# A change to a kernel

A Trainium2 kernel in raw Bass. Each change is traced through the code before it is run; then its result is given, and at the end why.

## The inputs

From the reference program:

~~~python
kernel_name = 'mk_prb_d1_jaxref_r4_6a2564'
_drawn_inputs = setup_inputs
def setup_inputs(seed: int=0):
    np.random.seed(seed)
    _w = jnp.asarray
    def _L0_attn_setup():
        import jax, jax.numpy as jnp
        import numpy as np
        B, T, D = (2, 512, 256)
        H, W = (16, 64)
        HD = D // H
        key = jax.random.key(seed)
        ks = jax.random.split(key, 5)
        s = 0.02
        return {'x': jax.random.normal(ks[0], (B, T, D), dtype=jnp.float32), 'Wqkv': jax.random.normal(ks[1], (3 * D, D), dtype=jnp.float32) * s, 'bqkv': jax.random.normal(ks[2], (3 * D,), dtype=jnp.float32) * s, 'Wo': jax.random.normal(ks[3], (D, D), dtype=jnp.float32) * s, 'bo': jax.random.normal(ks[4], (D,), dtype=jnp.float32) * s}
    _L0_attn_in = _L0_attn_setup()
    def _L0_ffn_setup():
        import jax, jax.numpy as jnp
        import numpy as np
        DIM = 256
        HIDDEN = 768
        SCALE = 1.0 / 127.0
        def _dequant(w_int, dtype):
            return w_int.astype(dtype) * jnp.asarray(SCALE, dtype)
        key = jax.random.key(seed)
        k_x, k_g, k_u, k_d = jax.random.split(key, 4)
        x = jax.random.normal(k_x, (4, 512, DIM), dtype=jnp.float32)
        w_gate = jax.random.randint(k_g, (HIDDEN, DIM), -127, 128, dtype=jnp.int32)
        w_up = jax.random.randint(k_u, (HIDDEN, DIM), -127, 128, dtype=jnp.int32)
        w_down = jax.random.randint(k_d, (DIM, HIDDEN), -127, 128, dtype=jnp.int32)
        return {'x': x, 'w_gate': w_gate, 'w_up': w_up, 'w_down': w_down}
    _L0_ffn_in = _L0_ffn_setup()
    _d = {'L0_attn_x': _L0_attn_in['x'], 'L0_attn_Wqkv': _L0_attn_in['Wqkv'], 'L0_attn_bqkv': _L0_attn_in['bqkv'], 'L0_attn_Wo': _L0_attn_in['Wo'], 'L0_attn_bo': _L0_attn_in['bo'], 'L0_ffn_w_gate': _L0_ffn_in['w_gate'], 'L0_ffn_w_up': _L0_ffn_in['w_up'], 'L0_ffn_w_down': _L0_ffn_in['w_down']}
    _x0 = _d['L0_attn_x']
    _d['L0_attn_x'] = jax.random.normal(jax.random.fold_in(jax.random.key(seed), 1), (1, 4096, 256), dtype=_x0.dtype)
    del _x0
    return _d
def setup_inputs(seed=0):
    import zlib
    import numpy as np
    out = dict(_drawn_inputs(seed))
    spreads = {}
    factors = {'L0_attn_Wqkv': 64.0, 'L0_attn_bqkv': 64.0, 'L0_attn_Wo': 64.0, 'L0_attn_bo': 64.0}
    for name, (base, spread) in spreads.items():
        noise = np.random.default_rng([zlib.crc32(name.encode()), seed]).standard_normal(out[name].shape)
        drawn = base * np.exp(spread * noise) if base else spread * noise
        out[name] = jnp.asarray(drawn.astype(out[name].dtype))
    for name, factor in factors.items():
        out[name] = (out[name] * factor).astype(out[name].dtype)
    return out
~~~

## The kernel

This version passes the check below. Parts that the changes do not touch are left out, as marked.

~~~python
from contextlib import ExitStack
import numpy as np
import concourse.bass as bass
from concourse import mybir
ALU = mybir.AluOpType
ACT = mybir.ActivationFunctionType
AX = mybir.AxisListType
F32 = mybir.dt.float32
F32R = mybir.dt.float32r
BF16 = mybir.dt.bfloat16
I32 = mybir.dt.int32
P = 128
T, D, HID = 4096, 256, 768
H, HD, W = 16, 16, 64
CH = 256
NC = T // CH
TPC = CH // P
KT = D // P
HT = HID // P
NQ = 4
QH = H // NQ
ROWS = 6 * HD + 1
VALID = 6 * HD
AUG = 112
SELR = W + 3 * H
NEG = -1.0e38
EPS = 1e-5
QSCALE = 1.0 / float(np.sqrt(HD))
WSCALE = 1.0 / 127.0
VW = HD + 1
PRODUCTS = ((0, 0), (0, 1), (1, 0), (1, 1), (0, 2), (2, 0))
WQKV, WO, WG = 0, KT * 6, KT * 6 + KT * 2
WU = WG + KT * HT
WD = WU + KT * HT
NBLK = WD + HT * 2
# ... lines 36 to 45 left out
    sel = np.zeros((SELR, H, P), np.float32)
    sel[:W] = mask[:, None, :]
    for part in range(3):
        for g in range(H):
            sel[W + part * H + g, g, :] = 1.0
    left = np.zeros((P, W), np.float32)
# ... lines 52 to 56 left out
        "mask4": np.tile(mask[:, None, :], (1, QH, 1)).astype(bf),
# ... lines 58 to 60 left out
def layer_program(nc, x, Wqkv, bqkv, Wo, bo, w_gate, w_up, w_down,
# ... lines 62 to 67 left out
    scratch = nc.dram_tensor("qk_parts_dram", (2, 2, P, 3, 2, CH), BF16, kind="Internal").ap()
    with ExitStack() as ctx:
        def sb(name, shape, dt):
            return ctx.enter_context(nc.sbuf_tensor(name, shape, dt))
        def sem(name):
            return ctx.enter_context(nc.semaphore(name))
# ... lines 74 to 76 left out
        ps_t = [bank(f"ps_t{i}") for i in range(2)]
        ps_y = [bank(f"ps_y{i}") for i in range(2)]
        ps_d = [bank(f"ps_d{i}") for i in range(2)]
        identity = sb("identity", [P, P], F32)
        identity_b = sb("identity_b", [P, P], BF16)
        pair_eye = sb("pair_eye", [W, P], BF16)
        mask_quad = sb("mask_quad", [W, QH * P], BF16)
        mask_sel = sb("mask_sel", [SELR, H, P], BF16)
        minus_half = sb("minus_half", [P, TPC], F32)
        eps = sb("eps", [P, TPC], F32)
        one = sb("one", [P, H], F32)
        minus_one = sb("minus_one", [P, H], F32)
# ... lines 89 to 92 left out
        w_hi = sb("w_hi", [P, NBLK, P], F32R)
        w_lo = sb("w_lo", [P, NBLK, P], F32R)
        raw_qkv = sb("raw_qkv", [P, 6, D], F32)
        raw_o = sb("raw_o", [P, 2, D], F32)
        raw_i = sb("raw_i", [P, 3, HT * D], I32)
        raw_f = raw_i[:].bitcast(F32)
# ... lines 99 to 106 left out
        xT_hi = sb("xT_hi", [P, 2, KT, CH], F32R)
        xT_lo = sb("xT_lo", [P, 2, KT, CH], F32R)
        x_bo = sb("x_bo", [P, 2, TPC, D], F32)
        qk_f = sb("qk_f", [P, 2, 2 * CH], F32)
        qk_parts = sb("qk_parts", [P, 2, 3, 2 * CH], BF16)
        v_f = sb("v_f", [P, TPC * D], F32)
        v_win = sb("v_win", [P, 2, TPC, 2, 2, H, VW], BF16)
        q_aug = [sb(f"q_aug{i}", [AUG, H // 2, 2, CH], BF16) for i in range(2)]
        k_aug = [sb(f"k_aug{i}", [AUG, H // 2, 2, W + CH], BF16) for i in range(2)]
        row_max = sb("row_max", [P, 2, H], F32)
        neg_max = sb("neg_max", [P, H], F32)
# ... lines 118 to 136 stand in the diff
        s_bq = sem("s_bq")
        s_int = sem("s_int")
# ... lines 139 to 144 stand in the diff
        s_ln = sem("s_ln")
        s_xn = sem("s_xn")
        s_xT = sem("s_xT")
# ... lines 148 to 151 left out
        s_qkf = sem("s_qkf")
# ... lines 153 to 156 left out
        s_vf = sem("s_vf")
# ... lines 158 to 162 left out
        s_vwin = sem("s_vwin")
# ... lines 164 to 166 left out
        s_mT = sem("s_mT")
        s_mrow = sem("s_mrow")
# ... lines 169 to 177 left out
        s_gt = sem("s_gt")
        s_hf = sem("s_hf")
        s_hhi = sem("s_hhi")
        s_hlo = sem("s_hlo")
        s_yT = sem("s_yT")
        s_yhi = sem("s_yhi")
        s_ylo = sem("s_ylo")
# ... lines 185 to 192 stand in the diff
                eng.wait_ge(s, count)
        def value(eng, count):
            if isinstance(count, int):
# ... lines 196 to 199 left out
        def sweep(eng, step):
            step(0, 0)
            step(1, 1)
            with eng.Fori(1, NC // 2 - 1) as i:
                step(2 * i, 0)
                step(2 * i + 1, 1)
            step(NC - 2, 0)
            step(NC - 1, 1)
        def is_last(c, n=1):
# ... lines 209 to 232 stand in the diff
                c1, t1 = value(sp, c + 1), value(sp, 8 * (c - 1))
                vw, qa, ka = (value(sp, n * c - m) for n, m in ((VA, 0), (QA, 0), (KA, 16)))
                split1, split2, st = value(sp, 2 * c + 1), value(sp, 2 * c + 2), value(sp, 16 * (c + 1))
                wait(sp, s_pv, t1)
                sp.wait_ge(s_vhi, c1)
                sp.wait_ge(s_vlo, c1)
                wait(sp, s_vwin, vw)
                sp.dma_start(v_win[W:P, b, :, :, 0], v_win[0:W, b, :, :, 1]).then_inc(s_vwin, 16)
# ... lines 241 to 254 left out
                for which in range(2):
                    sp.wait_ge(s_store[which], st)
                    for n, parts in enumerate(PRODUCTS):
                        rows = slice(HD * n, HD * n + HD)
                        src = scratch[b, which, :, parts[which]].rearrange("(h d) m t -> d h m t", d=HD)
# ... lines 260 to 265 left out
            def step(c, b):
                c0, c1 = value(sp, c), value(sp, c + 1)
                if not is_last(c, 2):
                    sp.wait_ge(s_xbo, c1)
                    sp.wait_ge(s_xn, c1)
                    sp.dma_start(x_in[:, b], x_c[c + 2]).then_inc(s_xin[b], 16)
                if not is_last(c):
                    lay_out(c + 1, 1 - b)
                if not is_first(c):
                    sp.wait_ge(s_res, c0)
                    sp.dma_start(out_c[c - 1], out_rows[:, 1 - b].rearrange("p (j d) -> p j d", j=TPC)) \
                        .then_inc(s_done[1 - b], 16)
            lay_out(0, 0)
            sweep(sp, step)
            sp.wait_ge(s_res, NC)
            sp.dma_start(out_c[NC - 1], out_rows[:, 1].rearrange("p (j d) -> p j d", j=TPC)).then_inc(s_done[1], 16)
            sp.wait_ge(s_done[0], 16 * (NC // 2))
            sp.wait_ge(s_done[1], 16 * (NC // 2))
# ... lines 284 to 293 stand in the diff
                    src = raw_f[:, n].rearrange("p (o d) -> p o d", o=HT)
# ... lines 295 to 312 stand in the diff
                    for j in range(TPC):
                        mm = pe.transpose(ps_d[0][:, k * CH + j * P:k * CH + (j + 1) * P],
                                          xn[:, j, k * P:(k + 1) * P], identity[:])
                mm.then_inc(s_xT, 1)
            def project(c, b, q_or_k):
# ... lines 318 to 324 stand in the diff
                for j in range(TPC):
# ... lines 326 to 332 stand in the diff
            def transpose_y(c):
                pe.wait_ge(s_y, 4 * (c + 1))
                for k in range(KT):
                    for j in range(TPC):
# ... lines 337 to 343 stand in the diff
                pe.wait_ge(s_hlo, HT * (c + 1))
                for j in range(TPC):
                    dst = ps_d[1][:, j * D:(j + 1) * D]
                    for k in range(KT):
                        tok = slice(k * CH + j * P, k * CH + (j + 1) * P)
                        blk = WO + k * 2
                        dense(dst, yT_hi[:, tok], yT_lo[:, tok],
                              w_hi[:, blk:blk + 2].rearrange("p a n -> p (a n)"),
                              w_lo[:, blk:blk + 2].rearrange("p a n -> p (a n)"), k == 0, False)
# ... lines 353 to 368 stand in the diff
                wait(pe, s_max, n - 1)
                pe.matmul(ps_s[u % 2][:], pair_eye[:], mask_quad[:], start=True, stop=False, skip_group_check=True)
                for i in range(QH):
                    g = QH * u + i
                    for half in range(2):
                        tok = j * P + half * W
                        mm = pe.matmul(ps_s[u % 2][half * W:(half + 1) * W, i * P:(i + 1) * P],
                                       q_aug[b][0:ROWS, g // 2, g % 2, tok:tok + W],
# ... lines 377 to 385 stand in the diff
                for i in range(QH):
                    g = QH * u + i
                    pe.matmul(ps_t[u % 2][:, i * P:(i + 1) * P], mask_sel[:, g], max_rows[:, j],
                              start=True, stop=False, skip_group_check=True)
                    for half in range(2):
                        tok = j * P + half * W
                        mm = pe.matmul(ps_t[u % 2][:, i * P + half * W:i * P + (half + 1) * W],
# ... lines 393 to 396 left out
            def weighted_v(t, j, b, u):
                n = NQ * t + u
                pe.wait_ge(s_phi, n + 1)
                pe.wait_ge(s_plo, n + 1)
                wait(pe, s_y, 2 * t - 1 + u // 2)
                dst = ps_y[u // 2]
                for i in range(QH):
                    g = QH * u + i
                    col = (g % 8) * 2 * VW
                    o = dst[:, col:col + 2 * VW].rearrange("p (a v) -> p a v", a=2)
                    hi, lo = p_hi[:, u % 2, i * P:(i + 1) * P], p_lo[:, u % 2, i * P:(i + 1) * P]
                    v_hi, v_lo = v_win[:, b, j, 0, :, head_of(g)], v_win[:, b, j, 1, :, head_of(g)]
                    pe.matmul(o, hi, v_hi, start=True, stop=False, skip_group_check=True)
# ... lines 410 to 444 stand in the diff
                        if ahead:
                            scores_by_query(t + 1, na, nbuf, u)
# ... lines 447 to 471 stand in the diff
            project(0, 0, 0)
# ... lines 473 to 490 stand in the diff
                act.wait_ge(s_ln, 4 * (c + 1))
                wait(act, s_xT, c)
                for j in range(TPC):
                    ins = act.activation(xn[:, j], x_in[:, b, j], ACT.Identity, scale=rstd[:, j:j + 1], bias=shift[:, j:j + 1])
                ins.then_inc(s_xn, 1)
            def x_high(c, b):
                act.wait_ge(s_xT, c + 1)
                wait(act, s_gu, HT * (c - 1))
                act.activation(xT_hi[:, b].rearrange("p k t -> p (k t)"), ps_d[0][:], ACT.Copy).then_inc(s_xhi, 1)
            def qk_out(c):
                for which in range(2):
                    act.wait_ge(s_proj, 3 * c + which + 1)
# ... lines 503 to 509 stand in the diff
                wait(act, s_out, c)
                act.activation(yT_hi[:], ps_d[1][:], ACT.Copy).then_inc(s_yhi, 1)
            def exponentials(t, u):
                n = NQ * t + u
                act.wait_ge(s_t, n + 1)
                wait(act, s_plo, n - 1)
                act.activation(p_f[:, u % 2], ps_t[u % 2][:], ACT.Exp).then_inc(s_exp, 1)
                act.wait_ge(s_exp, n + 1)
                wait(act, s_pv, n - 1)
                act.activation(p_hi[:, u % 2], p_f[:, u % 2], ACT.Copy).then_inc(s_phi, 1)
# ... lines 520 to 563 stand in the diff
            y_high(NC - 1)
        @block.vector
        def _(dve):
            def f32(ap):
                return ap.bitcast(F32)
            def moments(c, b):
                dve.wait_ge(s_xin[b], 16 * ((c - b) // 2 + 1) if isinstance(c, int) else 8 * (c - b) + 16)
# ... lines 571 to 574 left out
            def mean_and_variance(c):
                for j in range(TPC):
                    ins = dve.bn_aggr(meanvar[:, j], stats[:, j])
                ins.then_inc(s_mv, 1)
            def x_low(c, b):
                dve.wait_ge(s_xhi, c + 1)
                dve.tensor_tensor(xT_lo[:, b].rearrange("p k t -> p (k t)"), ps_d[0][:],
                                  f32(xT_hi[:, b].rearrange("p k t -> p (k t)")), ALU.subtract).then_inc(s_xlo, 1)
            def qk_high(c):
                for which in range(2):
                    dve.wait_ge(s_qkf, 4 * c + 2 * which + 2)
                    wait(dve, s_store[which], 16 * c)
                    dve.tensor_copy(qk_parts[:, which, 0], qk_f[:, which]).then_inc(s_qkhi, 1)
            def qk_middle(c):
                for which in range(2):
                    dve.wait_ge(s_qkr, 2 * c + which + 1)
# ... lines 591 to 598 stand in the diff
                wait(dve, s_vwin, VA * c)
                dve.tensor_copy(v_win[:, b, :, 0, 1, :, 0:HD], v_f[:].rearrange("p (j h d) -> p j h d", j=TPC, h=H)).then_inc(s_vhi, 1)
            def y_low(c):
                dve.wait_ge(s_yhi, c + 1)
                dve.tensor_tensor(yT_lo[:], ps_d[1][:], f32(yT_hi[:]), ALU.subtract).then_inc(s_ylo, 1)
            def residual(c, b):
                dve.wait_ge(s_out, c + 1)
                dve.wait_ge(s_xbo, c + 1)
                wait(dve, s_done[b], 16 * ((c - b) // 2) if isinstance(c, int) else 8 * (c - b))
                dve.tensor_tensor(out_rows[:, b], ps_d[1][:], x_bo[:, b].rearrange("p j d -> p (j d)"), ALU.add).then_inc(s_res, 1)
            def maxima(t, j, u):
                n = NQ * t + u
                dve.wait_ge(s_s, n + 1)
                if u == 0:
                    wait(dve, s_nm, 5 * (t - 1))
                dve.tensor_reduce(row_max[:, j, QH * u:QH * u + QH], ps_s[u % 2][:].rearrange("p (h s) -> p h s", h=QH),
                                  AX.X, ALU.max).then_inc(s_max, 1)
            def p_low(t, u):
                n = NQ * t + u
                dve.wait_ge(s_phi, n + 1)
# ... lines 619 to 636 stand in the diff
                    rows = slice(half * W, (half + 1) * W)
                    ins = dve.reciprocal(recip[rows, n8].rearrange("p (h m) -> p h m", m=2), v[rows, :, :, half, HD])
                ins.then_inc(s_rec, 1)
                dve.wait_ge(s_rec, 2 * t + n8 + 1)
                for half in range(2):
                    rows = slice(half * W, (half + 1) * W)
                    dst = y[rows, j].rearrange("p (m h d) -> p h m d", m=2, h=8)[:, 4 * n8:4 * n8 + 4]
                    r = recip[rows, n8].rearrange("p (h m a) -> p h m a", m=2, a=1).to_broadcast([W, 4, 2, HD])
                    ins = dve.tensor_tensor(dst, v[rows, :, :, half, 0:HD], r, ALU.mult)
                ins.then_inc(s_y, 1)
# ... lines 647 to 660 stand in the diff
                        if not (is_last(c) and j == 1):
                            maxima(t + 1, 1 - j, u)
                        p_low(t, u)
# ... lines 664 to 701 stand in the diff
        def _(pool):
            def scale_and_shift(c, b):
                pool.wait_ge(s_mv, c + 1)
                wait(pool, s_xn, c)
                pool.tensor_tensor(var_eps[:], meanvar[:, :, 1], eps[:], ALU.add).then_inc(s_ln, 1)
                pool.tensor_tensor(neg_mean[:], meanvar[:, :, 0], minus_one[:, 0:TPC], ALU.mult).then_inc(s_ln, 1)
                pool.wait_ge(s_ln, 4 * c + 2)
# ... lines 709 to 711 left out
            def split(c, b):
                for which in range(2):
                    pool.wait_ge(s_qkhi, 2 * c + which + 1)
                    pool.tensor_tensor(qk_f[:, which], qk_f[:, which], qk_parts[:, which, 0], ALU.subtract).then_inc(s_qkr, 1)
                for which in range(2):
                    pool.wait_ge(s_qkmid, 2 * c + which + 1)
                    pool.tensor_tensor(qk_parts[:, which, 2], qk_f[:, which], qk_parts[:, which, 1], ALU.subtract).then_inc(s_qklo, 1)
                pool.wait_ge(s_vhi, c + 1)
                pool.tensor_tensor(v_win[:, b, :, 1, 1, :, 0:HD], v_f[:].rearrange("p (j h d) -> p j h d", j=TPC, h=H),
                                   v_win[:, b, :, 0, 1, :, 0:HD], ALU.subtract).then_inc(s_vlo, 1)
            def add_bo(c, b):
                pool.wait_ge(s_xin[b], 16 * ((c - b) // 2 + 1) if isinstance(c, int) else 8 * (c - b) + 16)
                wait(pool, s_res, c - 1)
                pool.tensor_tensor(x_bo[:, b], x_in[:, b],
                                   bo_rows[:].rearrange("p (a n) -> p a n", a=1).to_broadcast([P, TPC, D]), ALU.add).then_inc(s_xbo, 1)
            def max_parts(t, j):
# ... lines 728 to 732 left out
                pool.tensor_tensor(parts[0], row_max[:, j], minus_one[:], ALU.mult).then_inc(s_nm, 1)
                pool.wait_ge(s_nm, base + 2)
                pool.tensor_tensor(neg_max_rest[:], neg_max[:], parts[0], ALU.subtract).then_inc(s_nm, 1)
                pool.wait_ge(s_nm, base + 3)
                pool.tensor_tensor(parts[1], neg_max_rest[:], one[:], ALU.mult).then_inc(s_nm, 1)
                pool.wait_ge(s_nm, base + 4)
                pool.tensor_tensor(parts[2], neg_max_rest[:], parts[1], ALU.subtract).then_inc(s_nm, 1)
            def step(c, b):
                if not is_last(c):
                    split(c + 1, 1 - b)
                    add_bo(c + 1, 1 - b)
                for j in range(TPC):
                    if not (is_last(c) and j == 1):
# ... lines 746 to 762 stand in the diff
_INS = ["L0_attn_x", "L0_attn_Wqkv", "L0_attn_bqkv", "L0_attn_Wo", "L0_attn_bo",
        "L0_ffn_w_gate", "L0_ffn_w_up", "L0_ffn_w_down"]
# ... lines 765 to 777 left out
~~~

## The check

Each version is built for the chip and then run in the instruction-level simulator with its race detector on. The run must end, and the outputs must be finite and agree with the reference within bounds. A version can fail by a data race, a semaphore race, a deadlock, NaN or inf, wrong values, a read of memory that it has not written, or a refusal by the build. The simulator fills memory that was never written with NaN and refuses most reads of bytes that still belong to an earlier tile.

## Change 1, to the kernel above

~~~diff
--- before.py
+++ after.py
@@ -118,19 +118,31 @@
         neg_max_rest = sb("neg_max_rest", [P, H], F32)
         max_cols = sb("max_cols", [P, SELR], BF16)
         max_rows = sb("max_rows", [SELR, 2, P], BF16)
-        p_f = sb("p_f", [P, 2, 512], F32)
+        p_f = raw_f[:, 0, 0:1024].rearrange("p (b n) -> p b n", b=2)
         p_hi = sb("p_hi", [P, 2, 512], BF16)
         p_lo = sb("p_lo", [P, 2, 512], BF16)
         recip = sb("recip", [P, 2, QH * 2], F32)
         y = sb("y", [P, TPC, D], F32)
         tanh_g = sb("tanh_g", [P, 2, CH], F32)
-        gate_t = sb("gate_t", [P, 2, CH], F32)
         h_f = sb("h_f", [P, 2, CH], F32)
-        h_hi = sb("h_hi", [P, HT, CH], F32R)
-        h_lo = sb("h_lo", [P, HT, CH], F32R)
+        h_hi = sb("h_hi", [P, 2, HT, CH], F32R)
+        h_lo = sb("h_lo", [P, 2, HT, CH], F32R)
         yT_hi = sb("yT_hi", [P, KT * CH], F32R)
         yT_lo = sb("yT_lo", [P, KT * CH], F32R)
         out_rows = sb("out_rows", [P, 2, TPC * D], F32)
+        rest_ends = sb("rest_ends", [P, 2], F32)
+        rest_squares = sb("rest_squares", [P, 2], F32)
+        rest_sum = sb("rest_sum", [P, 1], F32)
+        ones_col = sb("ones_col", [P, 1], F32)
+        rest_total = sb("rest_total", [1, 1], F32)
+        first_fills = [(one[:], 1.0), (minus_one[:], -1.0), (eps[:], EPS), (minus_half[:], -0.5), (ones_col[:], 1.0)]
+        fills = [(k_aug[b][VALID:AUG], 0.0) for b in range(2)]
+        fills += [(k_aug[0][0:VALID, :, :, 0:W], 0.0), (k_aug[0][VALID:ROWS, :, :, 0:W], NEG)]
+        fills += [(q_aug[b][VALID:ROWS], 1.0) for b in range(2)]
+        fills += [(v_win[W:P, 1, 1, :, 1, :, 0:HD], 0.0)]
+        fills += [(v_win[:, b, j, part, :, :, HD:VW], (1.0, 0.0)[part]) for part in range(2) for b in range(2) for j in range(TPC)]
+        NSET = len(first_fills) + len(fills)
+        s_ident = sem("s_ident")
         s_const = sem("s_const")
         s_raw = [sem(f"s_raw{i}") for i in range(5)]
         s_set = sem("s_set")
@@ -139,6 +151,8 @@
         s_wT = sem("s_wT")
         s_whi = sem("s_whi")
         s_wlo = sem("s_wlo")
+        s_rest = sem("s_rest")
+        s_restps = sem("s_restps")
         s_xin = [sem(f"s_xin{i}") for i in range(2)]
         s_stats = sem("s_stats")
         s_mv = sem("s_mv")
@@ -185,8 +199,7 @@
         s_out = sem("s_out")
         s_res = sem("s_res")
         s_done = [sem(f"s_done{i}") for i in range(2)]
-        NCONST = 9
-        NSET = 16
+        NCONST = 8
         QA, KA, VA = 16 * 6, 16 * 13, 16 * 3
         def wait(eng, s, count):
             if not isinstance(count, int) or count > 0:
@@ -209,24 +222,31 @@
             return isinstance(c, int) and c >= NC - n
         def is_first(c):
             return isinstance(c, int) and c == 0
+        def weight_bank(n):
+            return n % 2 if n < 3 else (n + 1) % 2
+        def hidden_bank(m):
+            return m % 2 if m < 3 else (m + 1) % 2
+        def maxima_bank(t, j):
+            return 0 if isinstance(t, int) and t == 0 else 1 - j
         block = ctx.enter_context(nc.Block())
         @block.sync
         def _(sp):
-            for i, (dst, src) in enumerate(((identity, ident), (identity_b, identb), (pair_eye, pair))):
-                sp.dma_start(dst[:], src).then_inc(s_const, 16)
             sp.dma_start(x_in[:, 0], x_c[0]).then_inc(s_xin[0], 16)
+            sp.dma_start(identity[:], ident).then_inc(s_ident, 16)
             sp.dma_start(raw_qkv[:], Wqkv.rearrange("(o p) d -> p o d", p=P)).then_inc(s_raw[0], 16)
-            sp.dma_start(raw_o[:], Wo.rearrange("(o p) d -> p o d", p=P)).then_inc(s_raw[1], 16)
-            for n, w in enumerate((w_gate, w_up, w_down)):
-                sp.dma_start(raw_i[:, n].rearrange("p (o d) -> p o d", d=w.shape[1]),
-                             w.rearrange("(o p) d -> p o d", p=P)).then_inc(s_raw[2 + n], 16)
-            sp.dma_start(mask_quad[:].rearrange("r (h s) -> r h s", h=QH), mask4).then_inc(s_const, 16)
-            sp.dma_start(mask_sel[:], sel).then_inc(s_const, 16)
-            sp.dma_start(max_cols[:, 0:W], left).then_inc(s_const, 16)
             with nc.allow_non_contiguous_dma(reason="biases, once"):
                 sp.dma_start(bqk[:], bq_cols).then_inc(s_const, 16)
             sp.dma_start(bv[:], bv_row.partition_broadcast(P)).then_inc(s_const, 16)
             sp.dma_start(bo_rows[:], bo_row.partition_broadcast(P)).then_inc(s_const, 16)
+            sp.dma_start(identity_b[:], identb).then_inc(s_const, 16)
+            sp.dma_start(pair_eye[:], pair).then_inc(s_const, 16)
+            sp.dma_start(mask_quad[:].rearrange("r (h s) -> r h s", h=QH), mask4).then_inc(s_const, 16)
+            sp.dma_start(mask_sel[:], sel).then_inc(s_const, 16)
+            sp.dma_start(max_cols[:, 0:W], left).then_inc(s_const, 16)
+            for n, w in enumerate((w_gate, w_up, w_down)):
+                sp.dma_start(raw_i[:, n].rearrange("p (o d) -> p o d", d=w.shape[1]),
+                             w.rearrange("(o p) d -> p o d", p=P)).then_inc(s_raw[2 + n], 16)
+            sp.dma_start(raw_o[:], Wo.rearrange("(o p) d -> p o d", p=P)).then_inc(s_raw[1], 16)
             sp.dma_start(x_in[:, 1], x_c[1]).then_inc(s_xin[1], 16)
             def lay_out(c, b):
                 prev = 1 - b
@@ -284,10 +304,13 @@
         @block.tensor
         def _(pe):
             def dense(dst, stat_hi, stat_lo, mov_hi, mov_lo, first, last):
-                pe.matmul(dst, stat_hi, mov_hi, start=first, stop=False, skip_group_check=True)
-                pe.matmul(dst, stat_lo, mov_hi, start=False, stop=False, skip_group_check=True)
-                return pe.matmul(dst, stat_hi, mov_lo, start=False, stop=last, skip_group_check=True)
-            def weights():
+                pairs = [(stat_hi, mov_hi), (stat_lo, mov_hi), (stat_hi, mov_lo)]
+                pairs = [(a, m) for a, m in pairs if a is not None and m is not None]
+                for n, (a, m) in enumerate(pairs):
+                    mm = pe.matmul(dst, a, m, start=first and n == 0, stop=last and n == len(pairs) - 1,
+                                   skip_group_check=True)
+                return mm
+            def weight_blocks():
                 blocks = [(raw_qkv[:, o, k * P:(k + 1) * P], 0) for k in range(KT) for o in range(6)]
                 blocks += [(raw_o[:, o, k * P:(k + 1) * P], 1) for k in range(KT) for o in range(2)]
                 for n in range(2):
@@ -295,18 +318,17 @@
                     blocks += [(src[:, o, k * P:(k + 1) * P], 2 + n) for k in range(KT) for o in range(HT)]
                 src = raw_f[:, 2].rearrange("p (o d) -> p o d", o=2)
                 blocks += [(src[:, o, k * P:(k + 1) * P], 4) for k in range(HT) for o in range(2)]
-                pe.wait_ge(s_const, 16 * NCONST)
-                for n in range(NBLK // 4):
-                    if n >= 2:
-                        pe.wait_ge(s_wlo, n - 1)
-                    for i in range(4):
-                        src, come = blocks[4 * n + i]
-                        if come < 2:
-                            pe.wait_ge(s_raw[come], 16)
-                        else:
-                            pe.wait_ge(s_int, come - 1)
-                        mm = pe.transpose(ps_d[n % 2][:, i * P:(i + 1) * P], src, identity[:])
-                    mm.then_inc(s_wT, 1)
+                return blocks
+            blocks = weight_blocks()
+            def transpose_weights(n):
+                for i in range(4):
+                    src, come = blocks[4 * n + i]
+                    if come < 2:
+                        pe.wait_ge(s_raw[come], 16)
+                    else:
+                        pe.wait_ge(s_int, come - 1)
+                    mm = pe.transpose(ps_d[weight_bank(n)][:, i * P:(i + 1) * P], src, identity[:])
+                mm.then_inc(s_wT, 1)
             def transpose_x(c):
                 pe.wait_ge(s_xn, c + 1)
                 for k in range(KT):
@@ -318,7 +340,7 @@
                 for m in range(2):
                     for k in range(KT):
                         blk = WQKV + k * 6 + 2 * q_or_k + m
-                        mm = dense(ps_d[q_or_k][:, m * CH:(m + 1) * CH], w_hi[:, blk], w_lo[:, blk],
+                        mm = dense(ps_d[1 - q_or_k][:, m * CH:(m + 1) * CH], w_hi[:, blk], w_lo[:, blk],
                                    xT_hi[:, b, k], xT_lo[:, b, k], k == 0, k == KT - 1)
                 mm.then_inc(s_proj, 1)
             def project_v(c, b):
@@ -326,7 +348,7 @@
                     for k in range(KT):
                         blk = WQKV + k * 6 + 4
                         tok = slice(j * P, (j + 1) * P)
-                        mm = dense(ps_d[0][:, j * D:(j + 1) * D], xT_hi[:, b, k, tok], xT_lo[:, b, k, tok],
+                        mm = dense(ps_d[1][:, j * D:(j + 1) * D], xT_hi[:, b, k, tok], xT_lo[:, b, k, tok],
                                    w_hi[:, blk:blk + 2].rearrange("p a n -> p (a n)"),
                                    w_lo[:, blk:blk + 2].rearrange("p a n -> p (a n)"), k == 0, k == KT - 1)
                 mm.then_inc(s_proj, 1)
@@ -337,7 +359,7 @@
                         mm = pe.transpose(ps_d[1][:, k * CH + j * P:k * CH + (j + 1) * P],
                                           y[:, j, k * P:(k + 1) * P], identity[:])
                 mm.then_inc(s_yT, 1)
-            def output(c):
+            def output(c, b, exact):
                 pe.wait_ge(s_yhi, c + 1)
                 pe.wait_ge(s_ylo, c + 1)
                 pe.wait_ge(s_hhi, HT * (c + 1))
@@ -353,16 +375,18 @@
                     for k in range(HT):
                         blk = WD + k * 2
                         tok = slice(j * P, (j + 1) * P)
-                        mm = dense(dst, h_hi[:, k, tok], h_lo[:, k, tok],
+                        mm = dense(dst, h_hi[:, b, k, tok], h_lo[:, b, k, tok],
                                    w_hi[:, blk:blk + 2].rearrange("p a n -> p (a n)"),
-                                   w_lo[:, blk:blk + 2].rearrange("p a n -> p (a n)"), False, k == HT - 1)
+                                   None if exact else w_lo[:, blk:blk + 2].rearrange("p a n -> p (a n)"),
+                                   False, k == HT - 1)
                 mm.then_inc(s_out, 1)
-            def gate_up(c, b, m):
+            def gate_up(c, b, m, exact):
                 for n, first in enumerate((WG, WU)):
                     for k in range(KT):
                         blk = first + k * HT + m
-                        mm = dense(ps_d[m % 2 if m < 3 else (m + 1) % 2][:, n * CH:(n + 1) * CH], w_hi[:, blk], w_lo[:, blk],
-                                   xT_hi[:, b, k], xT_lo[:, b, k], k == 0, k == KT - 1)
+                        mm = dense(ps_d[hidden_bank(m)][:, n * CH:(n + 1) * CH], w_hi[:, blk],
+                                   None if exact else w_lo[:, blk], xT_hi[:, b, k], xT_lo[:, b, k],
+                                   k == 0, k == KT - 1)
                 mm.then_inc(s_gu, 1)
             def scores_by_query(t, j, b, u):
                 n = NQ * t + u
@@ -377,9 +401,9 @@
                                        k_aug[b][0:ROWS, g // 2, g % 2, tok:tok + P],
                                        start=False, stop=(i == QH - 1), skip_group_check=True)
                 mm.then_inc(s_s, 1)
-            def transpose_max(t, j):
+            def transpose_max(t, bank_of):
                 pe.wait_ge(s_nm, 5 * (t + 1))
-                pe.transpose(ps_d[1][:].bitcast(BF16)[0:SELR, 0:P], max_cols[:], identity_b[:]).then_inc(s_mT, 1)
+                pe.transpose(ps_d[bank_of][:].bitcast(BF16)[0:SELR, 0:P], max_cols[:], identity_b[:]).then_inc(s_mT, 1)
             def scores_by_key(t, j, b, u):
                 n = NQ * t + u
                 wait(pe, s_exp, n - 1)
@@ -410,35 +434,26 @@
                     pe.matmul(o, hi, v_lo, start=False, stop=False, skip_group_check=True)
                     mm = pe.matmul(o, lo, v_hi, start=False, stop=True, skip_group_check=True)
                 mm.then_inc(s_pv, 1)
-            def step(c, b):
+            def step(c, b, exact):
                 nb = 1 - b
                 if not is_last(c):
                     wait(pe, s_hf, HT * c)
+                    if is_first(c):
+                        pe.wait_ge(s_mrow, 1)
                     transpose_x(c + 1)
-                if not is_first(c):
                     pe.wait_ge(s_mrow, 2 * c + 1)
-                    transpose_y(c - 1)
-                if not is_last(c):
                     pe.wait_ge(s_xhi, c + 2)
                     pe.wait_ge(s_xlo, c + 2)
                     project(c + 1, nb, 0)
-                    wait(pe, s_ylo, c)
-                    if is_first(c):
-                        pe.wait_ge(s_mrow, 1)
                     project(c + 1, nb, 1)
                     pe.wait_ge(s_qkf, 4 * c + 6)
                     project_v(c + 1, nb)
-                    pe.wait_ge(s_qkf, 4 * c + 8)
-                if not is_first(c):
-                    output(c - 1)
                 for j in range(TPC):
                     t = TPC * c + j
                     pe.wait_ge(s_mrow, t + 1)
                     ahead = not (is_last(c) and j == TPC - 1)
                     na, nbuf = (1, b) if j == 0 else (0, nb)
-                    if j == 0:
-                        pe.wait_ge(s_vwin, VA * (c + 1))
-                    elif ahead:
+                    if j == 1 and ahead:
                         pe.wait_ge(s_qaug, QA * (c + 2))
                         pe.wait_ge(s_kaug, KA * (c + 2) - 16)
                     for u in range(NQ):
@@ -447,25 +462,51 @@
                         scores_by_key(t, j, b, u)
                         if u < 3:
                             m = 3 * j + u
-                            if m == 0 and not is_last(c):
+                            if m == 0 and is_last(c):
+                                pe.wait_ge(s_hf, HT * c)
+                            elif m == 0:
+                                pe.wait_ge(s_qkf, 4 * c + 8)
+                            elif m == 1 and is_last(c):
+                                pe.wait_ge(s_mrow, 2 * c + 1)
+                            elif m == 1:
                                 pe.wait_ge(s_vf, c + 2)
-                            elif m == 0:
-                                pe.wait_ge(s_hf, HT * c)
-                            elif m == 1:
-                                wait(pe, s_res, c)
+                            elif m == 3:
+                                pe.wait_ge(s_mrow, 2 * c + 2)
+                            elif m == 4 and is_first(c):
+                                pe.wait_ge(s_hf, 2)
                             elif m == 4:
-                                pe.wait_ge(s_mrow, 2 * c + 2)
+                                pe.wait_ge(s_res, c)
                             else:
-                                pe.wait_ge(s_hf, HT * c + (m - 1 if m != 3 else 3))
-                            gate_up(c, b, m)
+                                pe.wait_ge(s_hf, HT * c + (1, 4)[m == 5])
+                            gate_up(c, b, m, exact)
                         if u >= 1:
                             weighted_v(t, j, b, u - 1)
-                    weighted_v(t, j, b, NQ - 1)
+                        elif j == 1:
+                            weighted_v(t - 1, 0, b, NQ - 1)
+                        elif not is_first(c):
+                            weighted_v(t - 1, 1, nb, NQ - 1)
+                        if u == 0 and j == 0:
+                            pe.wait_ge(s_vwin, VA * (c + 1))
+                    if j == 0 and not is_first(c):
+                        pe.wait_ge(s_hf, HT * c + 2)
+                        transpose_y(c - 1)
                     if ahead:
-                        pe.wait_ge(s_hf, HT * c + (2 if j == 0 else 5))
-                        transpose_max(t + 1, na)
-            weights()
-            pe.wait_ge(s_wlo, NBLK // 4)
+                        pe.wait_ge(s_hf, HT * c + (3 if j == 0 else 5))
+                        transpose_max(t + 1, j)
+                    if j == 0 and not is_first(c):
+                        output(c - 1, nb, exact)
+            def all_steps(exact):
+                sweep(pe, lambda c, b: step(c, b, exact))
+                weighted_v(2 * NC - 1, 1, 1, NQ - 1)
+                pe.wait_ge(s_hf, HT * NC)
+                transpose_y(NC - 1)
+                output(NC - 1, 1, exact)
+            pe.wait_ge(s_ident, 16)
+            for n in range(3):
+                if n == 2:
+                    pe.wait_ge(s_wlo, 1)
+                transpose_weights(n)
+            pe.wait_ge(s_wlo, 3)
             transpose_x(0)
             pe.wait_ge(s_xhi, 1)
             pe.wait_ge(s_xlo, 1)
@@ -473,18 +514,30 @@
             project(0, 0, 1)
             pe.wait_ge(s_qkf, 2)
             project_v(0, 0)
+            for n in range(3, NBLK // 4):
+                if n == 3:
+                    pe.wait_ge(s_qkf, 4)
+                elif n == 4:
+                    pe.wait_ge(s_vf, 1)
+                pe.wait_ge(s_wlo, n - 1)
+                transpose_weights(n)
+            pe.wait_ge(s_const, 16 * NCONST)
             pe.wait_ge(s_qaug, QA)
             pe.wait_ge(s_kaug, KA - 16)
             pe.wait_ge(s_set, NSET)
             for u in range(NQ):
                 scores_by_query(0, 0, 0, u)
-            pe.wait_ge(s_qkf, 4)
+            pe.wait_ge(s_wlo, NBLK // 4)
+            pe.wait_ge(s_rest, 5)
+            pe.matmul(ps_t[0][0:1, 0:1], rest_sum[:], ones_col[:], start=True, stop=True).then_inc(s_restps, 1)
             transpose_max(0, 0)
-            pe.wait_ge(s_vf, 1)
-            sweep(pe, step)
-            pe.wait_ge(s_hf, HT * NC)
-            transpose_y(NC - 1)
-            output(NC - 1)
+            pe.wait_ge(s_rest, 6)
+            rest = pe.alloc_register("rest")
+            pe.reg_load(rest, rest_total[:].bitcast(I32))
+            with pe.If_eq(rest, 0):
+                all_steps(True)
+            with pe.Else():
+                all_steps(False)
         @block.scalar
         def _(act):
             def normalise(c, b):
@@ -503,7 +556,7 @@
                     wait(act, s_qklo, 2 * (c - 1) + which + 1)
                     for m in range(2):
                         bias = bq_scaled[:, m:m + 1] if which == 0 else bqk[:, 2 + m:3 + m]
-                        act.activation(qk_f[:, which, m * CH:(m + 1) * CH], ps_d[which][:, m * CH:(m + 1) * CH],
+                        act.activation(qk_f[:, which, m * CH:(m + 1) * CH], ps_d[1 - which][:, m * CH:(m + 1) * CH],
                                        ACT.Identity, bias=bias, scale=(QSCALE, 1.0)[which]).then_inc(s_qkf, 1)
             def y_high(c):
                 act.wait_ge(s_yT, c + 1)
@@ -520,44 +573,49 @@
             def gate_tanh(c, m):
                 act.wait_ge(s_gu, HT * c + m + 1)
                 wait(act, s_gt, HT * c + m - 1)
-                src = ps_d[m % 2 if m < 3 else (m + 1) % 2]
+                src = ps_d[hidden_bank(m)]
                 act.activation(tanh_g[:, m % 2], src[:, 0:CH], ACT.Tanh, scale=0.5 * WSCALE).then_inc(s_tanh, 1)
-            def h_high(c, m):
+            def h_high(c, b, m):
                 act.wait_ge(s_hf, HT * c + m + 1)
-                wait(act, s_out, c)
-                act.activation(h_hi[:, m], h_f[:, m % 2], ACT.Copy).then_inc(s_hhi, 1)
+                wait(act, s_out, c - 1)
+                act.activation(h_hi[:, b, m], h_f[:, m % 2], ACT.Copy).then_inc(s_hhi, 1)
             def max_out(t, j):
                 act.wait_ge(s_mT, t + 1)
                 wait(act, s_t, NQ * (t - 1))
-                act.activation(max_rows[:, j], ps_d[1][:].bitcast(BF16)[0:SELR, 0:P], ACT.Copy).then_inc(s_mrow, 1)
+                act.activation(max_rows[:, j], ps_d[maxima_bank(t, j)][:].bitcast(BF16)[0:SELR, 0:P], ACT.Copy).then_inc(s_mrow, 1)
             def step(c, b):
                 if not is_last(c):
                     x_high(c + 1, 1 - b)
-                if not is_first(c):
-                    y_high(c - 1)
                 if not is_last(c):
                     qk_out(c + 1)
                 for j in range(TPC):
                     t = TPC * c + j
-                    if j == 1 and not is_last(c, 2):
-                        normalise(c + 2, b)
                     for u in range(NQ):
+                        if j == 1 and u == 2 and not is_last(c, 2):
+                            normalise(c + 2, b)
                         exponentials(t, u)
                         if u < 3:
                             gate_tanh(c, 3 * j + u)
                         if u >= 1:
-                            h_high(c, 3 * j + u - 1)
+                            h_high(c, b, 3 * j + u - 1)
+                    if j == 0 and not is_first(c):
+                        y_high(c - 1)
                     if not (is_last(c) and j == 1):
                         max_out(t + 1, 1 - j)
+            def weights_high(n):
+                act.wait_ge(s_wT, n + 1)
+                act.activation(w_hi[:, 4 * n:4 * n + 4].rearrange("p a n -> p (a n)"), ps_d[weight_bank(n)][:],
+                               ACT.Copy).then_inc(s_whi, 1)
+            normalise(0, 0)
+            for n in range(3):
+                weights_high(n)
+            x_high(0, 0)
             act.wait_ge(s_const, 16 * NCONST)
             act.activation(bq_scaled[:], bqk[:, 0:2], ACT.Copy, scale=QSCALE).then_inc(s_bq, 1)
-            normalise(0, 0)
-            for n in range(NBLK // 4):
-                act.wait_ge(s_wT, n + 1)
-                act.activation(w_hi[:, 4 * n:4 * n + 4].rearrange("p a n -> p (a n)"), ps_d[n % 2][:], ACT.Copy).then_inc(s_whi, 1)
             act.wait_ge(s_bq, 1)
-            x_high(0, 0)
             qk_out(0)
+            for n in range(3, NBLK // 4):
+                weights_high(n)
             normalise(1, 1)
             max_out(0, 0)
             sweep(act, step)
@@ -591,8 +649,10 @@
                     dve.tensor_copy(qk_parts[:, which, 1], qk_f[:, which]).then_inc(s_qkmid, 1)
             def v_high(c, b):
                 dve.wait_ge(s_proj, 3 * c + 3)
+                if is_first(c):
+                    dve.wait_ge(s_const, 16 * NCONST)
                 wait(dve, s_vlo, c)
-                dve.tensor_tensor(v_f[:].rearrange("p (j n) -> p j n", j=TPC), ps_d[0][:].rearrange("p (j n) -> p j n", j=TPC),
+                dve.tensor_tensor(v_f[:].rearrange("p (j n) -> p j n", j=TPC), ps_d[1][:].rearrange("p (j n) -> p j n", j=TPC),
                                   bv[:].rearrange("p (a n) -> p a n", a=1).to_broadcast([P, TPC, D]), ALU.add).then_inc(s_vf, 1)
                 dve.wait_ge(s_vf, c + 1)
                 wait(dve, s_pv, 8 * (c - 1))
@@ -619,18 +679,18 @@
                 dve.tensor_tensor(p_lo[:, u % 2], p_f[:, u % 2], p_hi[:, u % 2], ALU.subtract).then_inc(s_plo, 1)
             def hidden(c, m):
                 dve.wait_ge(s_tanh, HT * c + m + 1)
-                src = ps_d[m % 2 if m < 3 else (m + 1) % 2]
-                dve.scalar_tensor_tensor(gate_t[:, m % 2], tanh_g[:, m % 2], 1.0, src[:, 0:CH], ALU.add, ALU.mult).then_inc(s_gt, 1)
+                src = ps_d[hidden_bank(m)]
+                dve.scalar_tensor_tensor(tanh_g[:, m % 2], tanh_g[:, m % 2], 1.0, src[:, 0:CH], ALU.add, ALU.mult).then_inc(s_gt, 1)
                 dve.wait_ge(s_gt, HT * c + m + 1)
                 wait(dve, s_hhi, HT * c + m - 1)
-                dve.scalar_tensor_tensor(h_f[:, m % 2], gate_t[:, m % 2], 0.5 * WSCALE ** 3, src[:, CH:2 * CH],
+                dve.scalar_tensor_tensor(h_f[:, m % 2], tanh_g[:, m % 2], 0.5 * WSCALE ** 3, src[:, CH:2 * CH],
                                          ALU.mult, ALU.mult).then_inc(s_hf, 1)
-            def h_low(c, m):
+            def h_low(c, b, m):
                 dve.wait_ge(s_hhi, HT * c + m + 1)
-                dve.tensor_tensor(h_lo[:, m], h_f[:, m % 2], f32(h_hi[:, m]), ALU.subtract).then_inc(s_hlo, 1)
+                dve.tensor_tensor(h_lo[:, b, m], h_f[:, m % 2], f32(h_hi[:, b, m]), ALU.subtract).then_inc(s_hlo, 1)
             def normalise_y(c, t, j, n8):
                 dve.wait_ge(s_pv, NQ * t + 2 * n8 + 2)
-                if n8 == 0:
+                if n8 == 0 and j == 0:
                     wait(dve, s_yT, c)
                 v = ps_y[n8][:, 0:8 * 2 * VW].rearrange("p (h m a v) -> p h m a v", h=4, m=2, a=2)
                 for half in range(2):
@@ -647,14 +707,9 @@
             def step(c, b):
                 if not is_last(c):
                     x_low(c + 1, 1 - b)
-                if not is_first(c):
-                    y_low(c - 1)
-                if not is_last(c):
                     qk_high(c + 1)
                     v_high(c + 1, 1 - b)
                     qk_middle(c + 1)
-                if not is_first(c):
-                    residual(c - 1, 1 - b)
                 for j in range(TPC):
                     t = TPC * c + j
                     for u in range(NQ):
@@ -664,38 +719,54 @@
                         if u < 3:
                             hidden(c, 3 * j + u)
                         if u >= 1:
-                            h_low(c, 3 * j + u - 1)
-                        if u == 3:
+                            h_low(c, b, 3 * j + u - 1)
+                        if u == 0 and j == 1:
+                            dve.wait_ge(s_stats, min(c + 3, NC) if isinstance(c, int) else c + 3)
+                            normalise_y(c, t - 1, 0, 1)
+                            if not is_last(c, 2):
+                                mean_and_variance(c + 2)
+                        elif u == 0 and not is_first(c):
+                            normalise_y(c - 1, t - 1, 1, 1)
+                        elif u == 3:
                             normalise_y(c, t, j, 0)
+                    if j == 0 and not is_first(c):
+                        y_low(c - 1)
+                        residual(c - 1, 1 - b)
                     if j == 0 and not is_last(c, 2):
                         moments(c + 2, b)
-                        dve.wait_ge(s_stats, c + 3)
-                    normalise_y(c, t, j, 1)
-                    if j == 0 and not is_last(c, 2):
-                        mean_and_variance(c + 2)
+            def weights_low(n):
+                dve.wait_ge(s_whi, n + 1)
+                span = slice(4 * n, 4 * n + 4)
+                dve.tensor_tensor(w_lo[:, span].rearrange("p a n -> p (a n)"), ps_d[weight_bank(n)][:],
+                                  f32(w_hi[:, span].rearrange("p a n -> p (a n)")), ALU.subtract).then_inc(s_wlo, 1)
             moments(0, 0)
             dve.wait_ge(s_stats, 1)
             mean_and_variance(0)
             for n in range(3):
-                dve.wait_ge(s_raw[2 + n], 16)
-                dve.tensor_copy(raw_f[:, n], raw_i[:, n]).then_inc(s_int, 1)
-            for n in range(NBLK // 4):
-                dve.wait_ge(s_whi, n + 1)
-                span = slice(4 * n, 4 * n + 4)
-                dve.tensor_tensor(w_lo[:, span].rearrange("p a n -> p (a n)"), ps_d[n % 2][:],
-                                  f32(w_hi[:, span].rearrange("p a n -> p (a n)")), ALU.subtract).then_inc(s_wlo, 1)
-            dve.wait_ge(s_const, 16 * NCONST)
+                weights_low(n)
+            x_low(0, 0)
             dve.wait_ge(s_set, NSET)
-            x_low(0, 0)
             qk_high(0)
             v_high(0, 0)
             qk_middle(0)
+            for n in range(3):
+                dve.wait_ge(s_raw[2 + n], 16)
+                dve.tensor_copy(raw_f[:, n], raw_i[:, n]).then_inc(s_int, 1)
+            for n in range(3, NBLK // 4):
+                weights_low(n)
+            dve.wait_ge(s_wlo, NBLK // 4)
+            rest = f32(w_lo[:, WG:NBLK].rearrange("p a n -> p (a n)"))
+            dve.tensor_reduce(rest_ends[:, 0:1], rest, AX.X, ALU.max).then_inc(s_rest, 1)
+            dve.tensor_reduce(rest_ends[:, 1:2], rest, AX.X, ALU.min).then_inc(s_rest, 1)
             moments(1, 1)
             dve.wait_ge(s_stats, 2)
             mean_and_variance(1)
             for u in range(NQ):
                 maxima(0, 0, u)
+            dve.wait_ge(s_restps, 1)
+            dve.tensor_copy(rest_total[:], ps_t[0][0:1, 0:1]).then_inc(s_rest, 1)
             sweep(dve, step)
+            normalise_y(NC - 1, 2 * NC - 1, 1, 1)
             y_low(NC - 1)
             residual(NC - 1, 1)
         @block.gpsimd
@@ -746,17 +817,24 @@
                         max_parts(TPC * c + j + 1, 1 - j)
                     if j == 0 and not is_last(c, 2):
                         scale_and_shift(c + 2, b)
-            fills = [(one[:], 1.0), (minus_one[:], -1.0), (eps[:], EPS), (minus_half[:], -0.5)]
-            fills += [(tile[:], 0.0) for tile in (*k_aug, *q_aug, v_win)]
-            fills += [(k_aug[0][VALID:ROWS, :, :, 0:W], NEG), (q_aug[0][VALID:ROWS], 1.0), (q_aug[1][VALID:ROWS], 1.0)]
-            fills += [(v_win[:, b, j, 0, :, :, HD:VW], 1.0) for b in range(2) for j in range(TPC)]
-            for n, (tile, value_set) in enumerate(fills):
+            def fill(n, tile, first_value):
                 wait(pool, s_set, n)
-                pool.memset(tile, value_set).then_inc(s_set, 1)
+                pool.memset(tile, first_value).then_inc(s_set, 1)
+            for n, (tile, first_value) in enumerate(first_fills):
+                fill(n, tile, first_value)
+            pool.wait_ge(s_set, len(first_fills))
             scale_and_shift(0, 0)
+            pool.wait_ge(s_ln, 4)
+            for n, (tile, first_value) in enumerate(fills):
+                fill(len(first_fills) + n, tile, first_value)
+            pool.wait_ge(s_set, NSET)
+            split(0, 0)
             pool.wait_ge(s_const, 16 * NCONST)
-            split(0, 0)
             add_bo(0, 0)
+            pool.wait_ge(s_rest, 2)
+            pool.tensor_tensor(rest_squares[:], rest_ends[:], rest_ends[:], ALU.mult).then_inc(s_rest, 1)
+            pool.wait_ge(s_rest, 3)
+            pool.tensor_tensor(rest_sum[:], rest_squares[:, 0:1], rest_squares[:, 1:2], ALU.add).then_inc(s_rest, 2)
             scale_and_shift(1, 1)
             max_parts(0, 0)
             sweep(pool, step)
~~~

### Trace

1. The diff in order.
 - Allocation: `p_f` becomes a view of `raw_f[:, 0, 0:1024]`; `gate_t` goes; `h_hi`/`h_lo` gain a buffer index; rest tiles, `ones_col`, fill lists, `s_ident`, `s_rest`, `s_restps` are new; NCONST 9 to 8.
 - Helpers `weight_bank`, `hidden_bank`, `maxima_bank`; the load order on SP.
 - PE: `dense` drops None operands; weights split in two runs; Q/K banks swapped, V to `ps_d[1]`; `weighted_v` of u=3 deferred; `transpose_y`/`output` moved to mid-step; a register branch on `rest_total`.
 - ACT, DVE and Pool follow.

2. Counts. DMAs on `s_const`: bqk, bv, bo_rows, identity_b, pair_eye, mask_quad, mask_sel, max_cols, which is 8, and identity has moved to `s_ident`. NSET is 5 + (2+2+2+1+8) = 20, and the same lists are filled. NBLK = 12+4+12+12+12 = 52, so 13 groups. `s_rest`: DVE 1+1, Pool 1+2, DVE 1, giving 2, 3, 5, 6; the waits are 2, 3, 5, 6. All agree.

3. Startup weight banks. n=0,1,2 use 0,1,0; n=3,4,... use 0,1,0,.... n=2 waits `s_wlo` 1. After n=2 PE waits `s_wlo` 3, then transpose_x(0) writes bank 0. project(0,0,0) writes bank 1, project(0,0,1) bank 0, after `s_xhi`, `s_xlo`. V waits `s_qkf` 2, Q having left bank 1. Group n=3, bank 0, waits `s_qkf` 4 (K out). n=4, bank 1, waits `s_vf` 1. n=5 in bank 0 waits `s_wlo` 4, which covers group 3. The first three groups are exactly the 12 QKV blocks, so the projections have their weights.

4. Startup order for deadlock. ACT: normalise(0), high 0-2, x_high, const, qk_out(0). normalise needs `s_ln` 4 from Pool, which needs eps and minus_half, first fills. DVE: moments, weights_low 0-2, x_low, `s_set` 20, qk_high, v_high, qk_middle. qk_middle needs Pool's `s_qkr`; Pool's split runs after NSET. v_high's `s_vf` does not need split's end. DVE then converts the integers; PE at n=3 needs `raw_o` (come 1) only. No cycle.

5. Is raw slot 0 free when `p_f` writes it? Gate weights are read by transposes of groups 4-6 from `raw_f[:, 0]`. The first Exp follows `s_t`, which PE raises after `s_wlo` 13. 1024 floats fit in HT*D = 1536. ACT's write is ordered through PE after the DVE conversion too. It closes.

6. Fills. Whole-tile zeroing is narrowed. k_aug[0] rows 0-95 for columns 0-63 are zeroed, row 96 NEG; rows 96-111 get 0 for both buffers first, and NEG overwrites after a wait. PE reads `0:ROWS`, 97 rows. q_aug rows 96 are 1. For k_aug[1] row 96 must be 0, and is. Data columns come from lay_out's DMAs, whose lines are partly left out; VALID=96 rows equal six PRODUCTS of 16 rows. v_win: lower half [0:W] gets both window index 1 data from v_high/split over all partitions; `v_win[W:P, ..., 0]` is a copy from `[0:W, ..., 1]` of the same buffer. The other, `[0:W, ..., 0]`, would for j=0 come from the previous buffer's upper half; for c=0 that is buffer 1, j=1, `[W:P]`, window 1, which the new fill zeroes: `v_win[W:P, 1, 1, :, 1, :, 0:HD]`. The column HD:VW is filled for every b, j, part. It matches a zero window for the first block.
 Is that fill ordered with v_high(1) writing buffer 1? DVE waited NSET. lay_out(0) waits `s_vhi`, which follows `s_set` 20. Closed. lay_out's K and Q DMAs wait `s_store`, after qk_high, likewise after NSET. Partition starts of 96 and 64 are quadrant starts.

7. Maxima bank. transpose_max(0,0) writes bank 0; max_out(0,0) has t=0, so bank 0. Bank 0's last group n=11 (bank (12)%2=0) has been drained by `s_wlo` 13. In a step, transpose_max(t+1, j) writes bank j; max_out(t+1, 1-j) reads `1-(1-j)` = j. In the Fori t is a value and 1-j holds. At step 0, j=0: max_out(1,1) reads bank 0, matching.

8. Step banks, middle c. transpose_x(c+1) writes bank 0: waits `s_hf` 6c (bank 0's m=5: hidden_bank(5)=0, m=3 also 0). Bank 1 from the previous step: m=4, then transpose_max at j=1. project(c+1,0) writes bank 1 after `s_mrow` 2c+1. Project K writes bank 0 after `s_xhi`/`s_xlo` c+2. V in bank 1 waits `s_qkf` 4c+6. m=0, bank 0, waits `s_qkf` 4c+8. m=1, bank 1, waits `s_vf` c+2. m=2, bank 0, waits `s_hf` 6c+1. After j=0's loop transpose_y writes bank 1 with `s_hf` 6c+2 (m=1 done). transpose_max bank 0 waits 6c+3 (m=2 done). output writes bank 1 after `s_yhi`, `s_ylo`. m=3, bank 0, waits `s_mrow` 2c+2. m=4, bank 1, waits `s_res` c. m=5, bank 0, waits 6c+4. transpose_max(t+1, 1) writes bank 1 after 6c+5 (m=4). All users are separated. Step 0: m=4 waits `s_hf` 2. Last step: m=0 waits `s_hf` 6c, m=1 waits `s_mrow` 2c+1. Closed.

9. Deferred PV. weighted_v(t-1,·,3) runs in u=0 of block t. p_hi slot 1 is still t-1's u=3; exponentials(t,1) wait `s_pv` 4t before overwriting p_hi. p_lo slot 1 at p_low(t,1) overwrites after `s_phi`, hence after `s_pv`. Exp's p_f at n waits `s_plo` n-1. For weighted_v n, `s_y` wait 2t-1+u//2: u=0 needs normalise_y(t-1, n8=0), u=2 needs 2t, raised by n8=1 of t-1. That n8=1 normalise is done by DVE at u=0 of block t; DVE's order at u=0: maxima, p_low, hidden, then normalise. PE's PV u=2 comes at u=3. Fine. `s_y` order: (t,0) at u=3, then (t,1) at next u=0: monotone. The old v buffer: lay_out waits `s_pv` 8(c-1) for call c; in step c it is lay_out(c+1), wait 8c, so PV of step c-1 u=3 must finish: PE does that at u=0 of step c.

10. Does that meet a cycle? PE u=0, j=0 of step c does weighted_v(t-1) before `s_vwin` 16*3*(c+1), which needs lay_out(c), needing `s_pv` 8(c-1) only. v_high(c+1) waits `s_pv` 8c, and DVE does v_high(c+1) before step c's p_low; but pv reaching 8c needs PE's weighted_v at u=0 of step c, which follows PE's gate_up m=1? No: it follows m=0, at u=0. That m=0 waits `s_qkf` 4c+8, raised by ACT. PV's needs are `s_phi`, `s_plo` 4(t-1)+4 and `s_y` 2(t-1), and are from step c-1. Before it PE runs scores_by_query(t+1,·,0), which waits `s_max` n-1, already met by step c-1's maxima, and scores_by_key u=0, which waits `s_exp` of the prior block. `s_mrow` 2c+1 is prior too. `s_qkf` 4c+8 needs qk_out(c+1), waiting `s_proj` and `s_qklo` of c. Pool's split(c) was complete. qk_high(c+1) waits `s_store` 16c, by lay_out(c). No cycle.

11. The Pool side: max_parts(t+1) needs maxima, and `s_s`. scale_and_shift(c+2) waits `s_mv` c+3, now at DVE j=1, u=0. Pool at j=0 runs max_parts(2c+1) and then blocks on `s_mv`; DVE at j=1, u=0 needs maxima(t+1), after `s_s`; its `s_nm` wait for t=2c+1 is 5(t+1-1) = 10c+10, already raised. normalise(c+2) sits at ACT j=1, u=2, with `s_ln` after it; DVE reaches it without exp u=2. Fine.

12. normalise_y waits `s_yT` only at n8=0, j=0, for c. At step c, j=0, u=3 it overwrites y, needing `s_yT` = c, which is transpose_y(c-1), issued by PE after the j=0 loop. DVE at u=3 blocks on `s_yT` c. PE before transpose_y: weighted_v(t, u=2) at u=3 waits `s_y` 2t, raised at u=0. `s_hf` 6c+2 is earlier. transpose_y's `s_y` 4c: normalise (c-1, j=1, n8=1) at u=0. PE's u=3 needs only `s_phi`, `s_plo` for u=2 and `s_exp`. So PE arrives without DVE's u=3 normalise. No cycle. DVE's y_low(c-1) then follows normalise(c,t,0,0); PE's transpose_max waits 6c+3, done at u=2. ACT: y_high before max_out; PE issues transpose_max after transpose_y, independent. PE output waits `s_hhi`, `s_hlo` 6c for step c-1: h_low m=5 at u=3 done.

13. h buffers: h_high(c) waits `s_out` c-1, i.e. output(c-2), the same buffer. h_low follows `s_hhi`. x_high(c+1) overwrites the xT buffer of c-1: `s_gu` 6c holds. tanh_g in place: gate_tanh m waits `s_gt` m-1, but the second DVE op now also reads tanh_g[:, m%2]. Is ACT's tanh for m+2 ordered after `s_hf` of m? It waits `s_gu` m+2's count. gate_up m=2 waits `s_hf` 1, m=3 (needs `s_hf` 2): it follows, in PE order, the `s_hf` 6c+3 wait before transpose_max. m=4 needs 3: same. m=5 waits 4. m=0 needs the former m=4 and m=1 m=5: the `s_hf` 6c wait. All hold.

14. The branch. rest max²+min² sums to 0 only if all w_lo from WG to the end are 0; integers up to 127 survive the F32R rounding or take the Else. rest_sum is F32, the matmul is [128,1] by [128,1] into `ps_t[0]`, then read by DVE; scores_by_key later rewrites `ps_t[0]` after `s_rest` 6. `pe.reg_load` reads SBUF bits; -0 cannot arise from squares. The two branches emit the same increments; the other engines run one program. Nested Fori inside If uses the engine's own control flow. `w_lo` is in F32R and read bitcast. reg_load waits on `s_rest` 6, which its engine's sequencer meets first.

15. moments(1,1), and the left-out wait in `moments` for `s_ln`, show no conflict: stats for c+2 are aggregated at j=1, u=0 after `s_stats`. `min(c + 3, NC)` at the last step waits 16, reached. y_high waits `s_out` c: yT_hi free. residual(c-1) uses bank 1 until `s_res` c. After the sweep PE waits `s_hf` 96 before transpose_y(15) in bank 1, where m=4 and no transpose_max remain; normalise_y(15, 31, 1, 1) precedes it on DVE.

16. Weighing: the riskiest new access is `tanh_g` updated in place; the `s_hf` waits before gate_up close it. The in-register branch rests on the builder, where the Trainium skill does not say. No fault stands, so the forecast is a pass.

Verdict before the run: it passes the check (chance of passing: 77 in 100).

### Result

The version deadlocked.

~~~text
DeadlockException: Deadlock detected!
simulate(): machine quiescent with 8 timeline(s) still parked — deadlock:
  Core 0: PE waits for PL, PL waits for DVE, DVE waits for PE.
  The program has branches, so an instruction said to be still to come may never run.
  Core 0: PE is stuck at I-1308 (Matmult, kernel.py:406): s_nm (Sem141) is 15 and must be >= 20. PL I-8570 (TensorTensor, kernel.py:803) would add 1, but comes 2 instructions after I-8567, where PL is stuck; 44 more instructions would add to it.
  Core 0: PL is stuck at I-8567 (TensorTensor, kernel.py:796): s_res (Sem161) is 0 and must be >= 1. DVE I-7651 (TensorTensor, kernel.py:668) would add 1, but comes 1 instruction after I-7650, where DVE is stuck; 5 more instructions would add to it.
  Core 0: DVE is stuck at I-7650 (EventSemaphore, just before kernel.py:668): s_out (Sem160) is 0 and must be >= 1. PE I-1348 (Matmult, kernel.py:310) would add 1, but comes 38 instructions after I-1308, where PE is stuck; 11 more instructions would add to it.
  Core 0: ACT is stuck at I-6793 (EventSemaphore, just before kernel.py:585): s_mT (Sem142) is 3 and must be >= 4. PE I-1308 (Matmult, kernel.py:406) would add 1, but PE is stuck at it; 19 more instructions would add to it.
  Core 0: SP is stuck at I-181 (DMACopy, kernel.py:296): s_res (Sem161) is 0 and must be >= 1. DVE I-7651 (TensorTensor, kernel.py:668) would add 1, but comes 1 instruction after I-7650, where DVE is stuck; 5 more instructions would add to it.
~~~

## Trying a fix

The message closes a ring in step c=1. PE waits for `s_nm` 20, the wait of `transpose_max(3, 0)`; it is at 15. Pool, which must raise it in `max_parts(3, 1)`, stands earlier, in `add_bo(2, 0)`, at `s_res` 1. DVE's `residual(0, 1)` would raise that but waits for `s_out` 1, which PE raises in `output(0, ...)`, placed after `transpose_max`. Change 1 set this off by moving `output(c - 1)` behind the j=0 `transpose_max`; step 11 overlooked `add_bo`. The repair must let `max_parts(2c+1)` run without `s_res` c. Moving `add_bo` behind it on Pool does so and keeps the new PE order. ACT at `s_mT` and SP at `s_res` only follow. The j=1 `transpose_max` follows `output`, so it has no such ring.

~~~diff
--- before.py
+++ after.py
@@ -812,8 +812,9 @@
                 if not is_last(c):
                     split(c + 1, 1 - b)
-                    add_bo(c + 1, 1 - b)
                 for j in range(TPC):
                     if not (is_last(c) and j == 1):
                         max_parts(TPC * c + j + 1, 1 - j)
+                    if j == 0 and not is_last(c):
+                        add_bo(c + 1, 1 - b)
                     if j == 0 and not is_last(c, 2):
                         scale_and_shift(c + 2, b)
~~~

`max_parts(2c+1)` now precedes the wait for `s_res` c, so PE passes `transpose_max`, issues `output(c - 1)`, and DVE releases `add_bo`. `scale_and_shift(c + 2)` still needs DVE at j=1, after `residual`, so no new ring appears. SP needs `s_xbo` c+1 in step c, raised by Pool in step c-1; increment counts stay. The remaining risk is a race or a wrong value in later steps, which the deadlock hid. Chance of passing: 83 in 100.

The patched version passed the check.

The run confirms that the patch cures the deadlock at this shape; the patched version was not run on a chip. It gives up starting `add_bo` ahead of the j = 0 `max_parts`. Putting `output(c - 1, nb, exact)` before `transpose_max(t + 1, j)` on PE would be another place, not tried, so "The repair must let `max_parts(2c+1)` run without `s_res` c" is too strong. The first lines of `max_parts`, 728 to 732, are left out; that no wait in them needs `output(c - 1)` rests on the run. One slip in the cause: "`residual(0, 1)`" is `residual(0, 0)`, since 1 - b is 0 in step 1.

## Why change 1 failed

The deciding rule is that a wait holds up everything behind it on its queue. The Trainium skill's PSUM page calls the Vector and GpSimd queues strict FIFO and has matmuls start and complete in program order, and the program fixes the semaphore counts, so a chip would hang too (not run). Before the change `output(c - 1)` and `residual(c - 1, 1 - b)` stood ahead of the j loop, so neither depended on that step's `max_parts`.

The trace in hindsight. Step 11 went wrong: "Pool at j=0 runs max_parts(2c+1) and then blocks on `s_mv`". Pool's printed `step` runs `split(c + 1, 1 - b)` and `add_bo(c + 1, 1 - b)` first, and the wait on `s_res` in `add_bo` was never set against the moved `residual`. Step 12 tested only the `s_hf` wait before `transpose_max` and called it independent. The `pe.wait_ge(s_nm, 5 * (t + 1))` inside it, standing before `output`, was not followed to Pool.

Step 11 also miscounts: for `maxima(2c + 2, ...)` the `s_nm` wait is 5 * (2c + 1) = 10c + 5, not 10c + 10. It is met by `max_parts(2c, ...)`. Step 10 slips in the same way: `qk_high(c + 1)` waits `s_store` 16 * (c + 1), not 16c; `lay_out(c)` still meets it. In step 12 the "only" for PE's u=3 leaves out the wait on `s_max` in `scores_by_query(t + 1, ...)`, which DVE meets at its u=1.

To carry over. When a change moves a producer later on its queue, list every wait on its semaphore, also on engines whose order the change leaves alone, and check that nothing queued behind such a wait is needed, directly or through other engines, by what now precedes the producer.
